# A change to a kernel

A Trainium2 kernel in raw Bass. Each change is traced through the code before it is run; then its result is given, and at the end why.

## The inputs

From the reference program:

~~~python
kernel_name = 'mk_gnn_resnorm_d1_gnn_r8_f4eb6c'
_drawn_inputs = setup_inputs
def setup_inputs(seed: int=0):
    np.random.seed(seed)
    _w = jnp.asarray
    def _rec_inputs():
        import jax
        import jax.numpy as jnp
        _gk = jax.random.key(seed)
        x = -0.0005121 + 1.001 * jax.random.normal(jax.random.fold_in(_gk, 1), (12500, 64), jnp.float32)
        src = jax.random.randint(jax.random.fold_in(_gk, 2), (200000,), 0, 12500, jnp.int32)
        dst = jnp.minimum((12500 * jax.random.uniform(jax.random.fold_in(_gk, 3), (200000,)) ** 2.0).astype(jnp.int32), 99999)
        _o = jnp.argsort(dst, stable=True)
        src = src[_o]
        dst = dst[_o]
        edge_attr_32 = 0.000216709 + 1.00012 * jax.random.normal(jax.random.fold_in(_gk, 12), (200000, 32), jnp.float32)
        return (x, src, dst, edge_attr_32)
    x, src, dst, edge_attr_32 = _rec_inputs()
    def _L0_gnn_setup():
        import jax, jax.numpy as jnp
        import numpy as np
        N_NODES = 6250
        N_EDGES = 100000
        D_NODE = 64
        D_EDGE = 32
        D_HID = 128
        def _mlp(x, W1, b1, W2, b2):
            return jax.nn.relu(x @ W1 + b1) @ W2 + b2
        key = jax.random.key(seed)
        ks = jax.random.split(key, 12)
        inp = {'nodes': jax.random.normal(ks[0], (N_NODES, D_NODE), dtype=jnp.float32), 'row': jax.random.randint(ks[1], (N_EDGES,), 0, N_NODES, dtype=jnp.int32), 'col': jax.random.randint(ks[2], (N_EDGES,), 0, N_NODES, dtype=jnp.int32), 'edge_features': jax.random.normal(ks[3], (N_EDGES, D_EDGE), dtype=jnp.float32)}
        d_in_msg = 2 * D_NODE + D_EDGE
        inp['mW1'] = jax.random.normal(ks[4], (d_in_msg, D_HID), dtype=jnp.float32) / np.sqrt(d_in_msg)
        inp['mb1'] = jnp.zeros((D_HID,), dtype=jnp.float32)
        inp['mW2'] = jax.random.normal(ks[5], (D_HID, D_NODE), dtype=jnp.float32) / np.sqrt(D_HID)
        inp['mb2'] = jnp.zeros((D_NODE,), dtype=jnp.float32)
        d_in_upd = 2 * D_NODE
        inp['uW1'] = jax.random.normal(ks[6], (d_in_upd, D_HID), dtype=jnp.float32) / np.sqrt(d_in_upd)
        inp['ub1'] = jnp.zeros((D_HID,), dtype=jnp.float32)
        inp['uW2'] = jax.random.normal(ks[7], (D_HID, D_NODE), dtype=jnp.float32) / np.sqrt(D_HID)
        inp['ub2'] = jnp.zeros((D_NODE,), dtype=jnp.float32)
        return inp
    _L0_gnn_all = _L0_gnn_setup()
    _L0_gnn_in = {k: v for k, v in _L0_gnn_all.items() if k in ('mW1', 'mb1', 'mW2', 'mb2', 'uW1', 'ub1', 'uW2', 'ub2')}
    del _L0_gnn_all
    return {'x': x, 'src': src, 'dst': dst, 'edge_attr_32': edge_attr_32, 'L0_gnn_mW1': _L0_gnn_in['mW1'], 'L0_gnn_mb1': _L0_gnn_in['mb1'], 'L0_gnn_mW2': _L0_gnn_in['mW2'], 'L0_gnn_mb2': _L0_gnn_in['mb2'], 'L0_gnn_uW1': _L0_gnn_in['uW1'], 'L0_gnn_ub1': _L0_gnn_in['ub1'], 'L0_gnn_uW2': _L0_gnn_in['uW2'], 'L0_gnn_ub2': _L0_gnn_in['ub2']}
def setup_inputs(seed=0):
    import zlib
    import numpy as np
    out = dict(_drawn_inputs(seed))
    spreads = {'L0_gnn_mb1': (0.0, 0.1),
     'L0_gnn_mb2': (0.0, 0.1),
     'L0_gnn_ub1': (0.0, 0.311),
     'L0_gnn_ub2': (0.0, 0.1)}
    factors = {}
    for name, (base, spread) in spreads.items():
        noise = np.random.default_rng([zlib.crc32(name.encode()), seed]).standard_normal(out[name].shape)
        drawn = base * np.exp(spread * noise) if base else spread * noise
        out[name] = jnp.asarray(drawn.astype(out[name].dtype))
    for name, factor in factors.items():
        out[name] = (out[name] * factor).astype(out[name].dtype)
    return out
~~~

## The kernel

This version passes the check below. Parts that the changes do not touch are left out, as marked.

~~~python
import concourse.bass as bass
from concourse import mybir
from contextlib import ExitStack
N_NODES = 12500
N_EDGES = 200000
D = 64
DE = 32
DH = 128
P = 128
TPG = 4
GE = TPG * P
UNROLL = 8
GROUPS = -(-N_EDGES // (GE * UNROLL)) * UNROLL
ITERS = GROUPS // UNROLL
EDGES = GROUPS * GE
TILES = GROUPS * TPG
GPP = 4
GROWS = GROUPS // GPP
G_END = -(-N_EDGES // GE)
T_END = -(-N_EDGES // P)
WIN = 96
CB = 4
CHUNKS = -(-N_NODES // (P * CB))
CN = CB * P
CW = CB * D
BLOCKS = CHUNKS * CB
NODES = BLOCKS * P
REAL_BLOCKS = N_NODES // P
LAST_BASE = NODES - WIN
RING = 4
TRASH = NODES
AGG_ROWS = NODES + P
AGG_W = DH + 1
TAIL = 2
UPD_LAP = ITERS - CHUNKS + TAIL
TB = 4
TSTEPS = -(-BLOCKS // TB)
OWN_OF = (0, 0, 0, 0, 3, 0, 0, 0)
OWN_TILES = sum(OWN_OF)
OWN = OWN_TILES * P
OWN_N = OWN // UNROLL
OWN_DVE = 20
DVE_AHEAD = 12
ACT_AHEAD = 12
XPARTS = 8
XP = NODES // XPARTS
ASLOTS = UNROLL
BSLOTS = 6
EPS = 1e-5
assert WIN + DE == P and EDGES == TILES * P and GROWS * GPP == GROUPS and CHUNKS % TAIL == 1
assert UPD_LAP % 2 == 0 and ITERS % 2 == 1 and (ITERS - 1) * UNROLL < G_END <= GROUPS and 2 * GPP == UNROLL
def build(nc, x_rows, x_t, src_first, src_all, src_own, dst_groups, dst_tiles, edge_t,
          mw1, mb1, mw2, mb2, uw1, ub1, uw2, ub2, out):
    f32 = mybir.dt.float32
    i32 = mybir.dt.int32
    bf16 = mybir.dt.bfloat16
    u8 = mybir.dt.uint8
    ALU = mybir.AluOpType
    ACT = mybir.ActivationFunctionType
    X = mybir.AxisListType.X
    ds = bass.ds
    ET = mybir.EngineType
    ctx = ExitStack()
    with ctx:
        def sb(name, shape, dt=f32):
            return ctx.enter_context(nc.sbuf_tensor(name, shape, dt))
        def sem(name):
            return ctx.enter_context(nc.semaphore(name))
        def dram(name, shape, dt=f32):
            return nc.dram_tensor(name, shape, dt, kind="Internal").ap()
        src_table = dram("src_table", (NODES, DH))
        dst_table = dram("dst_table", (NODES, DH))
        base_i_dram = dram("window_base_i", (GROUPS,), i32)
        base_f_dram = dram("window_base_f", (GROUPS,))
        spread_dram = dram("window_spread", (GROUPS,))
        lag_dram = dram("window_lag", (GROUPS,))
        own_dram = dram("own_columns", (ITERS + 1, OWN), i32)
        agg_dram = dram("agg_rows", (AGG_ROWS, AGG_W))
        ident = sb("ident", [P, P])
        ident_bf = sb("ident_bf", [P, P], bf16)
        eps = sb("eps", [P, 1])
        iota_i = sb("iota_i", [P, WIN], i32)
        iota = sb("iota", [P, WIN])
        ones_bf = sb("ones_bf", [P, P], bf16)
        w_src = sb("w_src", [P, DH])
        b1_rows = sb("b1_rows", [P, DH])
        w_dst = sb("w_dst", [P, DH])
        w2_pad = sb("w2_pad", [DH, P])
        b2_col = sb("b2_col", [P, 1])
        u1 = sb("u1", [2 * D, DH])
        c1_col = sb("c1_col", [DH, 1])
        u2 = sb("u2", [DH, D])
        c2_rows = sb("c2_rows", [P, D])
        agg_t = sb("agg_t", [DH, NODES])
        xc = sb("xc", [P, NODES])
        resid = sb("resid", [P, BLOCKS * D])
        x_at = nc.lookup_mloc(xc).addr
        src_idx = sb("src_idx", [P, TILES + TPG], i32)
        slot_idx = sb("slot_idx", [P, 2, UNROLL * TPG], i32)
        dst_i = sb("dst_i", [P, TILES], i32)
        rel = sb("rel", [P, TILES])
        base_row = sb("base_row", [1, GROUPS], i32)
        base_lag2 = sb("base_lag2", [1, GROUPS + UNROLL], i32)
        spread_row = sb("spread_row", [1, GROUPS])
        lag_row = sb("lag_row", [1, GROUPS])
        path = sb("path", [1, 2], i32)
        lag_i = sb("lag_i", [GROWS, 1], i32)
        lag_f = sb("lag_f", [GROWS, 1])
        lag = sb("lag", [GROWS, GPP])
        base_mn = sb("base_mn", [GROWS, GPP])
        base_f = sb("base_f", [GROWS, GPP])
        base_i = sb("base_i", [GROWS, GPP], i32)
        dst_mx = sb("dst_mx", [GROWS, GPP])
        spread = sb("spread", [GROWS, GPP])
        ag = sb("ag", [P, UNROLL, TPG * DH])
        picks = sb("picks", [P, RING, GE])
        picked = sb("picked", [P, RING, DH])
        oh = sb("oh", [P, RING, TPG * WIN])
        own_list = sb("own_list", [1, 2, OWN], i32)
        own_x = sb("own_x", [D, 2, OWN])
        hid = sb("hid", [P, 2, TPG * DH])
        dst_g = resid[0:GROWS, 0:GPP * GE].bitcast(i32)
        dst_g_real = resid[0:GROWS, GPP * GE:2 * GPP * GE]
        own_i = resid[0:ITERS + 1, 3 * GPP * GE - OWN:3 * GPP * GE].bitcast(i32)
        base_all = resid[:, 2 * GPP * GE:2 * GPP * GE + GROUPS]
        a_out = [ag[:, n, :] for n in range(ASLOTS)]
        b_out = [picks[:, n, :] for n in range(RING)] + [hid[:, n, :] for n in range(BSLOTS - RING)]
        upd_h = [dst_i[:, v * CN:(v + 1) * CN].bitcast(f32) for v in range(TAIL)]
        upd_sq = [dst_i[:, TAIL * CN + v * CW:][:, 0:CW].bitcast(f32) for v in range(TAIL)]
        banks = [ctx.enter_context(nc.psum_tensor(f"bank{i}", [P, 512], f32)) for i in range(8)]
        ps_h, ps_o, ps_a = banks[0:2], banks[2:4], banks[4:6]
        s_first = sem("s_first")
        s_src = sem("s_src")
        s_dstg = sem("s_dstg")
        s_dstt = sem("s_dstt")
        s_wsrc = sem("s_wsrc")
        s_wdst = sem("s_wdst")
        s_b1 = sem("s_b1")
        s_wedge = sem("s_wedge")
        s_wupd = sem("s_wupd")
        s_resid = sem("s_resid")
        s_xt = [sem(f"s_xt{n}") for n in range(XPARTS)]
        s_const = sem("s_const")
        s_iota = sem("s_iota")
        s_ident = sem("s_ident")
        s_iotaf = sem("s_iotaf")
        s_ident_bf = sem("s_ident_bf")
        s_zero_dve = sem("s_zero_dve")
        s_zero_pool = sem("s_zero_pool")
        s_zero_w = sem("s_zero_w")
        s_zero_act = sem("s_zero_act")
        s_zero_w2 = sem("s_zero_w2")
        s_win = sem("s_win")
        s_base = sem("s_base")
        s_scratch = sem("s_scratch")
        s_back = sem("s_back")
        s_flag = sem("s_flag")
        s_own = sem("s_own")
        s_own_4 = sem("s_own_4")
        s_own_list = sem("s_own_list")
        s_own_dve = sem("s_own_dve")
        s_own_act = sem("s_own_act")
        s_rel = sem("s_rel")
        s_lag = sem("s_lag")
        s_a_mm = sem("s_a_mm")
        s_a_cp = sem("s_a_cp")
        s_a_st = [sem(f"s_a_st{n}") for n in range(ASLOTS)]
        s_b_mm = sem("s_b_mm")
        s_b_cp = sem("s_b_cp")
        s_b_st = [sem(f"s_b_st{n}") for n in range(BSLOTS)]
        s_gathered = [sem(f"s_gathered{i}") for i in range(UNROLL)]
        s_edge = [sem(f"s_edge{i}") for i in range(RING)]
        s_idx = sem("s_idx")
        s_opened = sem("s_opened")
        s_window = [sem(f"s_window{i}") for i in range(RING)]
        s_oh = sem("s_oh")
        s_oht_mm = sem("s_oht_mm")
        s_oht = sem("s_oht")
        s_h = sem("s_h")
        s_pre = sem("s_pre")
        s_relu = sem("s_relu")
        s_agg = sem("s_agg")
        s_added = sem("s_added")
        s_c2 = sem("s_c2")
        s_m1 = sem("s_m1")
        s_u = sem("s_u")
        s_m2 = sem("s_m2")
        s_hu = sem("s_hu")
        s_m3 = sem("s_m3")
        s_sum = sem("s_sum")
        s_summed = sem("s_summed")
        s_mean = sem("s_mean")
        s_red = sem("s_red")
        s_dev = sem("s_dev")
        s_sq = sem("s_sq")
        s_var = sem("s_var")
        s_std = sem("s_std")
        s_rstd = sem("s_rstd")
        s_norm = sem("s_norm")
        s_out = sem("s_out")
        def wait(eng, s, n):
            if not isinstance(n, int) or n > 0:
                eng.wait_ge(s, n)
        def upper_halves(ap):
            return ap.bitcast(bf16).rearrange("p (n two) -> p n two", two=2)[:, :, 1]
        def gathered_of(k, lap):
            return 16 * TPG + lap * 16 * gathered_tiles(k)
        def gathered_tiles(k):
            return TPG - OWN_OF[k]
        def has_own(k, lap):
            return OWN_OF[k] > 0 and not (isinstance(lap, int) and lap == 0)
        def fetch_own_list(sp, lap, par):
            sp.dma_start(own_list[0:1, par, :], own_dram[ds(lap + 1, 1), :]).then_inc(s_own_list, 16)
        def load_own(sp, k, lap, par):
            if k == 5 and not (isinstance(lap, int) and lap == ITERS - 1):
                if not (isinstance(lap, int) and lap == 0):
                    sp.wait_ge(s_own_dve, lap * UNROLL)
                    sp.wait_ge(s_own_act, lap * UNROLL)
                fetch_own_list(sp, lap + 1, 1 - par)
        def own_listed(eng, k, lap):
            if k == 0:
                eng.wait_ge(s_own_list, (lap + 1) * 16)
        def own_places(et, k, lap, par, a, b):
            if a == b or isinstance(lap, int) and lap == ITERS - 1:
                return []
            at = k * OWN_N
            return nc.values_load_multi_w_load_instructions(
                own_list[0:1, par, at + a:at + b], engines=(et,), min_val=x_at, max_val=x_at + 4 * (N_NODES - 1),
                skip_runtime_bounds_check_because="the address of a node's column in xc")[1]
        def own_columns(k, lap, par, a, places, copy, s_done):
            at = k * OWN_N + a
            for n, place in enumerate(places):
                done = copy(own_x[:, 1 - par, at + n:at + n + 1].bitcast(u8),
                            xc[0:D, :].bitcast(u8)[:, ds(place - x_at, 4)])
            if places:
                done.then_inc(s_done, 1)
        def own_columns_dve(k, lap, par, places):
            own_columns(k, lap, par, 0, places, nc.vector.tensor_copy, s_own_dve)
        def own_columns_act(k, lap, par, places):
            def copy(to, of):
                return nc.scalar.activation(to, of, ACT.Copy)
            own_columns(k, lap, par, OWN_DVE, places, copy, s_own_act)
        def gather(pool, g, k, lap, par, tiles=TPG):
            if k == 0 and not (isinstance(lap, int) and lap == 0):
                pool.wait_ge(s_idx, lap * 16)
            wait(pool, s_pre, g - UNROLL + 1)
            pool.sem_inc(s_opened, 1)
            for j in range(tiles):
                c = k * TPG + j
                pool.indirect_dma_start(
                    out=ag[:, k, j * DH:(j + 1) * DH], out_offset=None, in_=src_table,
                    in_offset=bass.IndirectOffsetOnAxis(ap=slot_idx[:, par, c:c + 1], axis=0),
                ).then_inc(s_gathered[k], 16)
        def load_edges(sp, g, k):
            r = k % RING
            wait(sp, s_h, g - RING + 1)
            sp.dma_start(picks[WIN:P, r, :], edge_t[:, ds(g * GE, GE)]).then_inc(s_edge[r], 16)
        def load_window(sp, g, k, base):
            r = k % RING
            wait(sp, s_h, g - RING + 1)
            sp.dma_start(picked[0:WIN, r, :], dst_table[ds(base, WIN), :]).then_inc(s_window[r], 16)
        def transpose_oh(pe, g, k):
            q, r = k % 2, k % RING
            wait(pe, s_oh, g + 1)
            wait(pe, s_oht, g - 1)
            half = upper_halves(oh[:, r, :])
            for j in range(TPG):
                last = nc.tensor.matmul(ps_o[q][0:WIN, j * P:(j + 1) * P], half[:, j * WIN:(j + 1) * WIN],
                                        ident_bf[:, :], start=True, stop=True)
            last.then_inc(s_oht_mm, 1)
        def hidden(pe, g, k, lap, par):
# ... lines 272 to 277 left out
            own = gathered_tiles(k) if has_own(k, lap) else TPG
            before_k = sum(OWN_OF[:k])
            for j in range(TPG):
                last = nc.tensor.matmul(ps_h[q][:, j * DH:(j + 1) * DH], picks[:, r, j * P:(j + 1) * P],
# ... lines 282 to 303 left out
        def copy_oh(g, k):
            act = nc.scalar
            q, r = k % 2, k % RING
            wait(act, s_oht_mm, g + 1)
            wait(act, s_h, g - RING + 1)
            act.activation(picks[0:WIN, r, :], ps_o[q][0:WIN, :], ACT.Copy).then_inc(s_oht, 1)
        def relu(g, k, lap):
            act = nc.scalar
            q = k % 2
            wait(act, s_pre, g + 1)
            if has_own(k, lap):
                at = gathered_tiles(k) * DH
                act.activation(hid[:, q, at:], ps_h[q][:, at:], ACT.Relu)
                act.activation(hid[:, q, 0:at], hid[:, q, 0:at], ACT.Relu).then_inc(s_relu, 1)
                return
            act.activation(hid[:, q, :], hid[:, q, :], ACT.Relu).then_inc(s_relu, 1)
        def one_hot(g, k):
            dve = nc.vector
            r = k % RING
            wait(dve, s_agg, g - RING + 1)
            grid = [P, TPG, WIN]
            dve.tensor_tensor(oh[:, r, :].rearrange("p (j w) -> p j w", w=WIN),
                              iota[:, None, :].to_broadcast(grid),
                              rel[:, ds(g * TPG, TPG)][:, :, None].to_broadcast(grid),
                              ALU.is_equal).then_inc(s_oh, 1)
        def add_source(g, k, lap):
            dve = nc.vector
            q = k % 2
            missing = G_END * TPG - T_END if isinstance(g, int) and g == G_END - 1 else 0
            wait(dve, s_gathered[k], gathered_of(k, lap) - 16 * missing)
            wait(dve, s_h, g + 1)
            wait(dve, s_agg, g - 1)
            w = (gathered_tiles(k) if has_own(k, lap) else TPG) * DH
            dve.tensor_tensor(hid[:, q, 0:w], ps_h[q][:, 0:w], ag[:, k, 0:w], ALU.add).then_inc(s_pre, 1)
        def next_indices(sp, k, lap, par):
            if k != 2 or isinstance(lap, int) and lap == ITERS - 1:
                return
            wait(sp, s_pre, lap * UNROLL)
            w = UNROLL * TPG
            sp.dma_start(slot_idx[:, 1 - par, :], src_all[:, ds((lap + 1) * w, w)]).then_inc(s_idx, 16)
        def add_window(g, k, base):
            dve = nc.vector
            q = k % 2
            wait(dve, s_agg, g + 1)
            wait(dve, s_added, g)
            to, cnt = agg_t[:, ds(base, WIN)], xc[D:P, ds(base, WIN)]
            dve.tensor_tensor(to, ps_a[q][:, 0:WIN], to, ALU.add)
            dve.tensor_tensor(cnt, ps_a[q][D:P, WIN:2 * WIN], cnt, ALU.add).then_inc(s_added, 1)
        def window_bases(eng, start, n):
            row, at = (base_lag2, start + 2) if eng is ET.DVE else (base_row, start)
            return nc.values_load_multi_w_load_instructions(
                row[0:1, ds(at, n)], engines=(eng,), min_val=0, max_val=LAST_BASE,
                skip_runtime_bounds_check_because="the chip clamps them to this range")[1]
        def stored_steps(n, slots):
            return len(range(n, TSTEPS, slots))
        def src_table_stored(eng):
            for n in range(ASLOTS):
                eng.wait_ge(s_a_st[n], stored_steps(n, ASLOTS) * 16)
        def dst_table_stored(eng):
            for n in range(BSLOTS):
                eng.wait_ge(s_b_st[n], stored_steps(n, BSLOTS) * 16)
        def step_blocks(n):
            return min(TB, BLOCKS - n * TB)
        def table_rows(table, n):
            return table[n * TB * P:(n * TB + step_blocks(n)) * P, :].rearrange("(b p) n -> p b n", p=P)
# ... lines 369 to 384 left out
        def act_src_table():
            act = nc.scalar
            for n in range(TSTEPS):
                w = step_blocks(n) * DH
                act.wait_ge(s_a_mm, n + 1)
                wait(act, s_a_st[n % ASLOTS], n // ASLOTS * 16)
                act.activation(a_out[n % ASLOTS][:, 0:w], banks[n % 4][:, 0:w], ACT.Copy).then_inc(s_a_cp, 1)
        def dve_dst_table():
            dve = nc.vector
            dve.wait_ge(s_b1, 16)
            for n in range(TSTEPS):
                nb = step_blocks(n)
                dve.wait_ge(s_b_mm, n + 1)
                wait(dve, s_b_st[n % BSLOTS], n // BSLOTS * 16)
                dve.tensor_tensor(b_out[n % BSLOTS][:, 0:nb * DH].rearrange("p (b n) -> p b n", n=DH),
                                  banks[n % 4][:, 0:nb * DH].rearrange("p (b n) -> p b n", n=DH),
                                  b1_rows[:, None, :].to_broadcast([P, nb, DH]), ALU.add).then_inc(s_b_cp, 1)
        def store_src_table(sp, steps):
            for n in steps:
                sp.wait_ge(s_a_cp, n + 1)
                sp.dma_start(table_rows(src_table, n),
                             a_out[n % ASLOTS][:, 0:step_blocks(n) * DH].rearrange("p (b n) -> p b n", n=DH)
                             ).then_inc(s_a_st[n % ASLOTS], 16)
        def store_dst_table(sp):
            for n in range(TSTEPS):
                sp.wait_ge(s_b_cp, n + 1)
                sp.dma_start(table_rows(dst_table, n),
                             b_out[n % BSLOTS][:, 0:step_blocks(n) * DH].rearrange("p (b n) -> p b n", n=DH)
                             ).then_inc(s_b_st[n % BSLOTS], 16)
# ... lines 414 to 436 left out
        def before(c):
            return c is not None and not (isinstance(c, int) and c == 0)
        def all_chunks(eng, chunk):
            with eng.Fori(0, CHUNKS // TAIL) as n:
                chunk([n * TAIL + v for v in range(TAIL)])
            chunk([CHUNKS - 1])
        def exists(g):
            return not isinstance(g, int) or g < G_END
        def windows_fit(eng, body, other):
            eng.wait_ge(s_flag, 2)
            widest = eng.value_load(path[0:1, 0:1], min_val=0, max_val=NODES)
            with eng.If(widest < WIN):
                body()
            with eng.Else():
                other()
# ... lines 452 to 485 left out
        DVE_STEPS = 4
# ... lines 487 to 543 left out
        def general_scalar():
            act = nc.scalar
            with act.Fori(0, T_END) as t:
                act.wait_ge(t_pre, t * 2 + 2)
                act.activation(g_h[:, 0:DH], g_pre, ACT.Relu).then_inc(t_relu, 1)
# ... lines 549 to 589 left out
        def general_row(dve, t):
            dve.tensor_tensor(g_scr[:, 1:2], trash_f[:, :], g_dcol, ALU.subtract).then_inc(t_row, 1)
            dve.wait_ge(t_row, t * 2 + 1)
            dve.tensor_tensor(g_scr[:, 2:3], g_scr[:, 1:2], g_scr[:, 0:1], ALU.mult).then_inc(t_row, 1)
            dve.wait_ge(t_row, t * 2 + 2)
            dve.tensor_tensor(g_to, g_scr[:, 2:3], g_dcol, ALU.add)
        stat = sb("stat", [P, TAIL, 4 * CB])
        def stats(c, v):
            return [stat[:, v or 0, n * CB:n * CB + filled(c)] for n in range(4)]
        def filled(c):
            return REAL_BLOCKS + 1 - c * CB if isinstance(c, int) and c == CHUNKS - 1 else CB
        def bank_of(v, n):
            return banks[7] if v is None else banks[v * 3 + n]
        def columns_of(t, c):
            return t[:, ds(c * CN, filled(c) * P)]
        def rows_of(c):
            return resid[:, ds(c * CW, filled(c) * D)]
        def blocks(ap):
            return ap.rearrange("p (b d) -> p b d", d=D)
        def pe_m1(c, v=None):
            pe = nc.tensor
            pe.wait_ge(s_c2, c + 1)
            nc.tensor.matmul(bank_of(v, 0)[:, 0:filled(c) * P], w2_pad[:, :], columns_of(agg_t, c),
                             start=True, stop=True).then_inc(s_m1, 1)
        def pe_m2(c, v=None):
            pe = nc.tensor
            pe.wait_ge(s_u, c + 1)
            nc.tensor.matmul(bank_of(v, 1)[:, 0:filled(c) * P], u1[:, :], columns_of(xc, c),
                             start=True, stop=True).then_inc(s_m2, 1)
        def pe_m3(c, v=None):
            pe = nc.tensor
            pe.wait_ge(s_hu, c + 1)
            for b in range(filled(c)):
                last = nc.tensor.matmul(bank_of(v, 2)[:, b * D:(b + 1) * D],
                                        upd_h[v or 0][:, b * P:(b + 1) * P], u2[:, :],
                                        start=True, stop=True)
            last.then_inc(s_m3, 1)
        def dve_c2(c):
            y = blocks(rows_of(c))
            nc.vector.tensor_tensor(y, y, c2_rows[:, None, :].to_broadcast([P, filled(c), D]), ALU.add
                                    ).then_inc(s_c2, 1)
        def dve_stack(c, v=None):
            dve = nc.vector
            dve.wait_ge(s_m1, c + 1)
            cnt = columns_of(xc, c)[D:P, :]
            dve.scalar_tensor_tensor(cnt, cnt, b2_col[D:P, 0:1], bank_of(v, 0)[D:P, 0:filled(c) * P],
                                     ALU.mult, ALU.add).then_inc(s_u, 1)
        def act_relu(c, v=None):
            act = nc.scalar
            act.wait_ge(s_m2, c + 1)
            n = filled(c) * P
            act.activation(upd_h[v or 0][:, 0:n], bank_of(v, 1)[:, 0:n], ACT.Relu, bias=c1_col[:, 0:1]
                           ).then_inc(s_hu, 1)
# ... lines 643 to 656 left out
        def act_square(c, v=None):
            act = nc.scalar
            act.wait_ge(s_dev, c + 1)
            act.activation(upd_sq[v or 0][:, 0:filled(c) * D], rows_of(c), ACT.Square).then_inc(s_sq, 1)
        def dve_variance(c, v=None):
            dve = nc.vector
            dve.wait_ge(s_sq, c + 1)
            dve.reduce_sum(stats(c, v)[2], blocks(upd_sq[v or 0][:, 0:filled(c) * D]), X).then_inc(s_var, 1)
        def act_deviation(c, v=None):
            act = nc.scalar
            act.wait_ge(s_var, c + 1)
            act.activation(stats(c, v)[3], stats(c, v)[2], ACT.Sqrt, bias=eps[:, 0:1], scale=1.0 / D
                           ).then_inc(s_std, 1)
        def dve_normalize(c, v=None):
            dve = nc.vector
            y = blocks(rows_of(c))
            rstd, _, _, std = stats(c, v)
            dve.wait_ge(s_std, c + 1)
            dve.reciprocal(rstd, std).then_inc(s_rstd, 1)
            dve.wait_ge(s_rstd, c + 1)
            dve.tensor_tensor(y, y, rstd[:, :, None].to_broadcast([P, filled(c), D]), ALU.mult
                              ).then_inc(s_norm, 1)
        def act_store(c):
            act = nc.scalar
            act.wait_ge(s_norm, c + 1)
            if isinstance(c, int) and c == CHUNKS - 1:
                whole, rest = divmod(N_NODES - c * CN, P)
                act.dma_start(out[c * CN + whole * P:, :],
                              rows_of(c)[0:rest, whole * D:(whole + 1) * D]).then_inc(s_out, 16)
            else:
                whole = CB
            act.dma_start(out[ds(c * CN, whole * P), :].rearrange("(b p) d -> p b d", p=P),
                          blocks(rows_of(c))[:, 0:whole, :]).then_inc(s_out, 16)
        def each(stage, cs):
            for v, c in enumerate(cs):
                stage(c, v)
        def pe_chunks(cs):
            each(pe_m1, cs)
            each(pe_m2, cs)
            each(pe_m3, cs)
        def act_chunks(cs):
            each(act_relu, cs)
            each(act_square, cs)
            each(act_deviation, cs)
            for c in cs:
                act_store(c)
        def dve_chunks(cs):
            for c in cs:
                dve_c2(c)
            each(dve_stack, cs)
            each(dve_center, cs)
            each(dve_variance, cs)
            each(dve_normalize, cs)
# ... lines 710 to 728 left out
            def windowed():
                for k in range(UNROLL):
                    gather(pool, UNROLL + k, k, 1, 1, gathered_tiles(k))
                with pool.Fori(1, (ITERS - 1) // 2) as i:
                    for par in range(2):
                        for k in range(UNROLL):
                            lap = i * 2 + par
                            gather(pool, lap * UNROLL + k, k, lap, par, gathered_tiles(k))
                for g in range((ITERS - 1) * UNROLL, G_END):
                    gather(pool, g, g % UNROLL, ITERS - 1, 0, min(gathered_tiles(g % UNROLL), T_END - g * TPG))
# ... lines 739 to 765 left out
            def load_weights():
                sp.wait_ge(s_zero_w2, 2)
                sp.dma_start(w2_pad[:, D:P], mw2).then_inc(s_wupd, 16)
                sp.dma_start(b2_col[D:P, :], mb2[:, None]).then_inc(s_wupd, 16)
                sp.dma_start(u1[:, :], uw1).then_inc(s_wupd, 16)
                sp.dma_start(c1_col[:, :], ub1[:, None]).then_inc(s_wupd, 16)
                sp.dma_start(u2[:, :], uw2).then_inc(s_wupd, 16)
                sp.dma_start(c2_rows[:, :], ub2[None, :].to_broadcast([P, D])).then_inc(s_wupd, 16)
            def load_x(c):
                if isinstance(c, int) and c == CHUNKS - 1:
                    whole, rest = divmod(N_NODES - c * CN, P)
                    sp.dma_start(resid[0:rest, (c * CB + whole) * D:(c * CB + whole + 1) * D],
                                 x_rows[c * CN + whole * P:, :]).then_inc(s_resid, 16)
                else:
                    whole = CB
                sp.dma_start(blocks(rows_of(c))[:, 0:whole, :],
                             x_rows[ds(c * CN, whole * P), :].rearrange("(b p) d -> p b d", p=P)
                             ).then_inc(s_resid, 16)
# ... lines 784 to 786 left out
                def lap(i, par):
                    bases = window_bases(ET.SP, i * UNROLL, UNROLL)
                    for k in range(UNROLL):
                        g = i * UNROLL + k
                        if exists(g):
                            load_window(sp, g, k, bases[k])
                            load_edges(sp, g, k)
                        next_indices(sp, k, i, par)
                        load_own(sp, k, i, par)
# ... lines 796 to 810 left out
            def general():
                dst_table_stored(sp)
                load_weights()
                with sp.Fori(0, CHUNKS - 1) as c:
                    load_x(c)
                load_x(CHUNKS - 1)
                general_sync()
# ... lines 818 to 828 left out
            def open_update():
                act.wait_ge(s_wupd, 96)
# ... lines 831 to 852 left out
                def finish(c):
                    act_square(c)
                    act_deviation(c)
                    act_store(c)
                laps(act, lap, open_update, finish, act_chunks)
            def general():
                open_update()
                general_scalar()
                all_chunks(act, act_chunks)
# ... lines 862 to 909 left out
            def open_update():
                dve.wait_ge(s_wupd, 96)
                dve.wait_ge(s_resid, (CHUNKS + 1) * 16)
# ... lines 913 to 952 left out
                def finish(c):
                    dve_variance(c)
                    dve_normalize(c)
                laps(dve, lap, open_update, finish, dve_chunks)
            def general():
                open_update()
                general_vector()
                all_chunks(dve, dve_chunks)
# ... lines 961 to 963 left out
            def open_update():
                pe.wait_ge(s_wupd, 96)
            def begin():
                pe.wait_ge(s_ident, 2)
                pe.wait_ge(s_wedge, 16 * RING)
                pe.wait_ge(s_const, 2)
                pe.wait_ge(s_ident_bf, 1)
                pe.wait_ge(s_b_cp, TSTEPS)
# ... lines 972 to 996 left out
                def finish(c):
                    pass
                laps(pe, lap, open_update, finish, pe_chunks)
            def general():
                begin()
                open_update()
                general_tensor()
                all_chunks(pe, pe_chunks)
            windows_fit(pe, windowed, general)
def kernel(x, src, dst, edge_attr_32, L0_gnn_mW1, L0_gnn_mb1, L0_gnn_mW2, L0_gnn_mb2,
# ... lines 1007 to 1017 left out
    arrays = {
# ... lines 1019 to 1022 left out
        "src_own": np.concatenate([np.concatenate(
            [src_p.reshape(ITERS, UNROLL, TPG, P)[:, k, TPG - OWN_OF[k]:, :].reshape(ITERS, OWN_OF[k] * P)
             for k in range(UNROLL)], axis=1), np.zeros((1, OWN), src_p.dtype)]),
        "dst_groups": dst_p.reshape(GROWS, GPP * GE),
# ... lines 1027 to 1034 left out
    args = [nc.dram_tensor(name, a.shape, mybir.dt.from_np(a.dtype), kind="ExternalInput").ap()
            for name, a in arrays.items()]
    out = nc.dram_tensor("out", (N_NODES, D), mybir.dt.float32, kind="ExternalOutput").ap()
# ... lines 1038 to 1040 left out
~~~

## The check

Each version is built for the chip and then run in the instruction-level simulator with its race detector on. The run must end, and the outputs must be finite and agree with the reference within bounds. A version can fail by a data race, a semaphore race, a deadlock, NaN or inf, wrong values, a read of memory that it has not written, or a refusal by the build. The simulator fills memory that was never written with NaN and refuses most reads of bytes that still belong to an earlier tile.

## Change 1, to the kernel above

~~~diff
--- before.py
+++ after.py
@@ -35,7 +35,7 @@
 UPD_LAP = ITERS - CHUNKS + TAIL
 TB = 4
 TSTEPS = -(-BLOCKS // TB)
-OWN_OF = (0, 0, 0, 0, 3, 0, 0, 0)
+OWN_OF = (0, 1, 0, 1, 0, 1, 0, 0)
 OWN_TILES = sum(OWN_OF)
 OWN = OWN_TILES * P
 OWN_N = OWN // UNROLL
~~~

### Trace

1. The diff has one hunk: `OWN_OF` becomes `(0, 1, 0, 1, 0, 1, 0, 0)`. It drives `OWN_TILES`, `OWN`, `OWN_N`, `gathered_tiles`, `has_own`, `before_k`, the split in `relu`, the width in `add_source`, the gather counts and waits, and the host array `src_own`. Buffers: `own_x`, `own_list`, `ag`, `hid`, `ps_h`. Semaphores: `s_gathered[k]`, `s_own_dve`, `s_own_act`.

2. Sizes. The sum was 3 and is 3. `OWN` = 384 and `OWN_N` = 48, split 20 for DVE and 28 for ACT. No shape changes, including the `own_i` view and `own_dram`. Space is unchanged.

3. Host layout. `src_own` takes `[:, k, TPG - OWN_OF[k]:, :]`. For k = 1, 3, 5 that is tile 3, giving (49, 128) each, concatenated in k order. For the others the slice `4:` is empty and reshapes to (49, 0). `before_k = sum(OWN_OF[:k])` gives 0, 1, 2 for k = 1, 3, 5, the same order. The exact `own_x` column expression in `hidden` is left out.

4. Do gather counts meet the waits? Lap 0 has `has_own` false and issues 4 gathers: `gathered_of(1, 0)` = 64. Lap 1 issues `gathered_tiles(1)` = 3, so 64 + 48 = 112, matching `64 + 1*16*3`. At lap 24 the wait is 64 + 24*48 = 1216, also matched. For k = 4 the count returns to four per lap: 64 + 64*lap, again matched. Every semaphore stays a multiple of 16, and the full total is awaited.

5. Last lap: `G_END` = 391, so groups 384 to 390 run, k = 0 to 6. `T_END` = 1563. Group 390 is k = 6 with `min(4, 1563 - 1560)` = 3 gathers; `missing` = 1 subtracts 16, which matches. k = 6 owns nothing, so the short group does not meet an own tile. Group 389, k = 5, issues min(3, 7) = 3 and owns tile 1559, which is real.

6. Does every column of `hid` get written? At k = 1, lap 1, `w` = 384 in `add_source`; `relu` uses `at` = 384 and writes `hid[:, q, 384:]` from `ps_h`, then rectifies 0:384. Together 512 columns. The ACT write follows `s_pre` ≥ g+1, and the DVE had waited `s_agg` ≥ g-1 first, so the aggregate of g-2 has left that `hid` slot. The DVE read of the bank is complete before ACT reads it, so these two do not collide.

7. Can PE overwrite `ps_h[q]` while ACT still reads it? Formerly group k = 4 had this reader, with k = 6 next in its bank; now k = 1, 3, 5 have it, with k = 3, 5, 7 following. The guard is in `hidden` or in the PE order around `aggregate`, both left out. If aggregate(g), which consumes the relu result, precedes hidden(g+2), any k is guarded. The printed lines do not contradict that.

8. When may `own_x[:, 1 - par]` be rewritten? Copies in lap L start at k = 0. The last reader in lap L-1 is now k = 5, group 8L-3, where it was 8L-4. `add_source(8L-3)` waits `s_h` ≥ 8L-2, which closes it for DVE provided the lap has issued it by then. For ACT, relu(8L-3) inherits that order through `s_pre`. `copy_oh(8L)` alone gives only `s_h` ≥ 8L-3, one short. A pipeline lag of at most two groups leaves the reader covered; `lap` is left out.

9. Are the copies ready for the first reader? It moves from k = 4 to k = 1, group 8L+9 for copies ended at group 8L+7. The `s_own_dve` and `s_own_act` waits of `hidden` are left out. The full count is 8 increments per lap on each. As a possible cycle: DVE work at 8L+7 needs hidden and aggregate through about 8L+7, which PE issues before hidden(8L+9) in an ordinary one-group lag. No cycle appears.

10. List traffic. `load_own` fetches at k = 5 after `s_own_dve` and `s_own_act` reach lap*8, so the old list's readers are done. `own_listed` and `own_places` are called at every k, and the 48 places do not depend on which k own tiles, since the sum of `OWN_OF` is still 3. Here k = 5 is merely a fetch slot.

11. Legality. An own matmul contracts over 64 partitions as before, with a 128-column output in one bank. `first_mm` clears bits across the bank, as the Trainium skill's PSUM page states, so here no other start in that bank may come between the two matmuls of a pair. With only tile 3 accumulated, and last, there are fewer ways to spoil it than with tiles 1 to 3.

12. Weighing: counts, widths and host order all follow from the tuple. The riskiest access is the rewriting of `own_x[:, 1 - par]` at k = 0 after the k = 5 read, closed by `wait(dve, s_h, g + 1)` in `add_source` and `wait(act, s_pre, g + 1)` in `relu`, given a short lag. Remaining doubt lies in left-out guards that might be fixed to k = 4. The forecast is a pass.

Verdict before the run: it passes the check (chance of passing: 82 in 100).

### Result

The version passed the check. It also gave the right result on a Trainium2 chip.

## Why change 1 passed

A near version failed with a semaphore race:

~~~text
SemaphoreRace: DVE (I-16048) waits for semaphore $164 s_gathered6 >= 2352, which can be met by Pool (I-633) (incremented it to 2336), Pool (I-636) (incremented it to 2352) and also by Pool (I-636) (incremented it to 2352), Pool (I-639) (incremented it to 2368): on hardware the wait may pass after either.
~~~

From that version to this one:

~~~diff
--- before.py
+++ after.py
@@ -36,5 +36,5 @@
 TB = 4
 TSTEPS = -(-BLOCKS // TB)
-OWN_OF = (0, 0, 1, 0, 1, 0, 1, 0)
+OWN_OF = (0, 1, 0, 1, 0, 1, 0, 0)
 OWN_TILES = sum(OWN_OF)
 OWN = OWN_TILES * P
~~~

The `OWN_OF` tuple could most easily have broken the last lap, where `missing` is 1 for group 390, which is k = 6. `add_source` waits for `gathered_of(k, lap) - 16 * missing`, which assumes that the padding tile would have been gathered. The gather count is `min(gathered_tiles(g % UNROLL), T_END - g * TPG)`.

With `OWN_OF[6]` = 0 these agree. Lap 0 gives 64, laps 1 to 47 add 64 each to reach 3072, and three last gathers reach 3120. The wait is 64 + 48*64 - 16 = 3120, the full total.

In the near version `OWN_OF[6]` = 1. Its gathers reach 64 + 47*48 = 2320 before the last lap, then 2336, 2352 and 2368, because min(3, 3) is still 3. The tile dropped as owned is the padding tile itself, yet 16 is subtracted again. The wait is 2368 - 16 = 2352, with three gathers able to supply it. That is the message: I-633, I-636 and I-639 bring 2336, 2352 and 2368, and DVE I-16048 may pass before all have landed, while it reads all three tiles of `ag`.

The rule is in the message, and the Trainium skill's DMA page agrees that an intermediate count does not tell which bytes have landed.

The trace in hindsight. The forecast was right. Step 5 decided it: it matched three gathers in group 390 with a wait lowered by 16, and noted that k = 6 owns nothing. It left the totals unwritten; both are 3120. Steps 7, 8, 9 and 11 rested on the left-out `hidden`, `aggregate` and `lap` and on a guessed pipeline lag. The result settles their doubts for this check: the `ps_h` reuse, the `own_x` rewrite after the k = 5 reader, the earlier first reader at k = 1, and guards possibly fixed to k = 4. The chip run gave the right result as well.

To carry over. When tiles move from gathered to locally supplied groups, recount issued gathers against the awaited total for the short last group, where a padding correction and an owned tile can both remove the same tile.
